# Graph network: max-aggregated edge messages, then basis-weighted relational sums

A Trainium2 kernel in raw Bass, and a series of changes to it. Each change is traced through the code, then its result is given.

The first phase streams node features in chunks through VectorE moments, ScalarE normalisation and TensorE transposes and projections, and stores the projected rows to `p_tab`. An edge phase then gathers rows by index on the GpSimd queue, runs a small edge network on TensorE and ScalarE, and takes running maxima per destination with a VectorE scan; bf16 marks prepared in `work`, another name for `aggT`, tell the scan where destinations change. Further windows are handled by `move_windows`, and a node update writes `h2_tab`. `sum_edges` gathers `h2_tab`, builds one-hot selections scaled by basis coefficients on VectorE, sums them in PSUM with TensorE, and ScalarE copies the sums out. Each engine runs its own stream, ordered by named semaphores that count by 16 for a DMA and by 1 for a compute instruction.

## The inputs

The reference program's inputs, by name, type and shape:

~~~text
x: float32 [12500, 128]
src: int32 [400000]
dst: int32 [400000]
edge_type_8: int32 [400000]
edge_weight: float32 [400000]
L0_gnn_W1: float32 [257, 128]
L0_gnn_b1: float32 [128]
L0_gnn_W2: float32 [128, 128]
L0_gnn_b2: float32 [128]
L0_gnn_U1: float32 [256, 128]
L0_gnn_c1: float32 [128]
L0_gnn_U2: float32 [128, 128]
L0_gnn_c2: float32 [128]
L1_gnn_weight: float32 [4, 128, 128]
L1_gnn_w_comp: float32 [8, 4]
L1_gnn_root_weight: float32 [128, 128]
L1_gnn_bias: float32 [128]
~~~

## The kernel

This version passes the check below. Parts that the changes do not touch are left out, as marked.

~~~python
import concourse.bass as bass
from concourse import mybir
from contextlib import ExitStack
P = 128
GT = 4
GE = GT * P
GPI = 8
TPI = GT * GPI
PPI = GPI // 2
TURN = 2 * GPI
BATCH = 4
AHEAD = 12
HOT = 2
LOGW = 6
W = 1 << LOGW
GPL = 16
LEAD = 4
PPL = GPL // 2
QUAD = 2
BANKS = 4
OCT = 4
BEHIND = 11
# ... lines 23 to 25 left out
def there(k):
    return not (isinstance(k, int) and k < 0)
def gnn(nc, x, dst, first, last, src_cols, dst_cols, next_cols, type_cols, w, W1, b1, W2, b2, U1, c1, U2, c2,
        basis, comp_t, root, bias, out, n_real):
    fp32, bf16, i32 = mybir.dt.float32, mybir.dt.bfloat16, mybir.dt.int32
    ALU, ACT, AX = mybir.AluOpType, mybir.ActivationFunctionType, mybir.AxisListType
    NP, D = x.shape
    NT = NP // P
    ET = src_cols.shape[1]
    EP = ET * P
    ITERS = ET // TPI
    NGRP = ITERS * GPI
    NPAIR = NGRP // 2
    NB, _, _ = basis.shape
    NR = comp_t.shape[1]
    CH = 7
    NCH = NT // CH
    CW = CH * P
    CA = 4 * P
    MP = 112
    MG = NGRP // MP
    HALF = 2 * GE
    EPS = 1e-5
    LOW = 3.0e38
    FAR = 2.0 ** 20
    assert NT % (2 * CH) == 0 and 7 * MG * GE // 2 <= NP and NGRP % MP == 0 and D == P and ITERS >= 3 and NCH >= 8
    p_tab = nc.dram_tensor("p_tab", (NP, D), fp32).ap()
    q_tab = nc.dram_tensor("q_tab", (NP + W, D), fp32).ap()
    h2_tab = nc.dram_tensor("h2_tab", (NP, D), fp32).ap()
    marks = nc.dram_tensor("marks", (2, EP), bf16).ap()
    relc_tab = nc.dram_tensor("relc_tab", (P, ET), bf16).ap()
# ... lines 57 to 62 left out
    def sem(name):
        return ctx.enter_context(nc.semaphore(name))
    def tensors(stack, tag=""):
        def sb(name, shape, dt):
            return stack.enter_context(nc.sbuf_tensor(name + tag, shape, dt))
        def ps(name, shape):
            return stack.enter_context(nc.psum_tensor(name + tag, shape, fp32))
        return sb, ps
    def row(v):
        return v.rearrange("(a n) -> a n", a=1)
    def col(v):
        return v.rearrange("(n a) -> n a", a=1)
# ... lines 75 to 85 left out
    def sweep(eng, step):
# ... lines 87 to 89 left out
            for s in range(TURN):
                step(i, s)
        for s in range(TURN):
            step(NGRP // TURN - 1, s)
    def marks_memory(work):
        n = MG * GE
        dI, pI = work[:, 0:n + 1].bitcast(i32), work[:, n:2 * n].bitcast(i32)
        b16 = work[:, 2 * n:2 * n + 3 * n // 2].bitcast(bf16)
        return dI, pI, b16[:, 0:n], b16[:, n:2 * n], b16[:, 2 * n:3 * n]
    def marks_sync(sp, m, base_b):
        dI, pI, cont, lowm, relb = m
        rows = dst[0:EP].rearrange("(p e) -> p e", p=MP)
        sp.dma_start(dI[0:MP, 1:MG * GE + 1], dst[1:EP + 1].rearrange("(p e) -> p e", p=MP)).then_inc(dst_loaded, 16)
        sp.dma_start(dI[0:MP, 0:1], rows[:, 0:1], allow_slow_non_contiguous=True).then_inc(prev_loaded, 16)
        sp.dma_start(base_b[:, :], first.partition_broadcast(P)).then_inc(base_loaded, 16)
    def marks_sync_store(sp, m, wide=False):
        dI, pI, cont, lowm, relb = m
        sp.wait_ge(mark_step, 4 if wide else 3)
        sp.dma_start(marks[0, :].rearrange("(p e) -> p e", p=MP), relb[0:MP, :]).then_inc(marks_stored, 16)
        sp.dma_start(marks[1, :].rearrange("(p e) -> p e", p=MP), lowm[0:MP, :]).then_inc(marks_stored, 16)
    def marks_sync_cols(sp, m):
        dI, pI, cont, lowm, relb = m
        sp.dma_start(dI[:, 0:ET], dst_cols).then_inc(cols_loaded, 16)
        sp.dma_start(pI[:, 0:ET], next_cols).then_inc(next_loaded, 16)
    def marks_sync_end(sp, relc):
        sp.wait_ge(cols_step, 2)
        sp.dma_start(relc_tab, relc).then_inc(relc_stored, 16)
        sp.wait_ge(marks_stored, 32)
        sp.wait_ge(relc_stored, 16)
    def marks_vector(dve, m, wide=False):
        dL = m[0][0:MP, :]
        cont, lowm, relb = (v[0:MP, :] for v in m[2:5])
        dI, pI = dL[:, 1:MG * GE + 1], dL[:, 0:MG * GE]
        g3 = lambda v: v.rearrange("p (g e) -> p g e", e=GE)
        base = g3(dI)[:, :, 0:1].to_broadcast([MP, MG, GE])
        dve.wait_ge(dst_loaded, 16)
        dve.wait_ge(prev_loaded, 16)
        nc.vector.tensor_tensor(cont, dI, pI, ALU.is_equal).then_inc(mark_step, 1)
        dve.wait_ge(mark_step, 1)
        nc.vector.tensor_scalar(lowm, cont, -1.0, LOW, ALU.add, ALU.mult).then_inc(mark_step, 1)
        dve.wait_ge(shift_set, 1)
        nc.vector.scalar_tensor_tensor(out=g3(relb), in0=g3(dI), scalar=shift[0:MP, 0:1], in1=base,
                                       op0=ALU.add, op1=ALU.subtract).then_inc(mark_step, 1)
        if wide:
            dve.wait_ge(mark_step, 2)
            last = g3(dI)[:, :, GE - 1:GE].to_broadcast([MP, MG, GE])
            nc.vector.tensor_tensor(g3(cont), g3(dI), last, ALU.not_equal).then_inc(wide_step, 1)
            dve.wait_ge(wide_step, 1)
            nc.vector.tensor_scalar(cont, cont, FAR, W - 0.5, ALU.mult, ALU.add).then_inc(wide_step, 1)
            dve.wait_ge(wide_step, 2)
            dve.wait_ge(mark_step, 3)
            nc.vector.tensor_tensor(relb, relb, cont, ALU.min).then_inc(mark_step, 1)
    def marks_vector_places(dve, m, base_b, relc):
        dcol, ncol = m[0][:, 0:ET], m[1][:, 0:ET]
        islast = m[2][:, 0:ET]
        g3 = lambda v: v.rearrange("p (g t) -> p g t", t=GT)
        dve.wait_ge(cols_loaded, 16)
        dve.wait_ge(next_loaded, 16)
        dve.wait_ge(base_loaded, 16)
        nc.vector.tensor_tensor(islast, dcol, ncol, ALU.not_equal).then_inc(cols_step, 1)
        nc.vector.scalar_tensor_tensor(out=g3(relc), in0=g3(dcol), scalar=shift[:, 0:1],
                                       in1=base_b[:, :].unsqueeze(2).to_broadcast([P, NGRP, GT]),
                                       op0=ALU.add, op1=ALU.subtract).then_inc(cols_step, 1)
    def marks_vector_lasts(dve, m, relc, relL):
        dve.wait_ge(cols_step, 2)
        nc.vector.scalar_tensor_tensor(out=relL[:, :], in0=relc, scalar=1.0, in1=m[2][:, 0:ET],
                                       op0=ALU.add, op1=ALU.mult).then_inc(cols_step, 1)
        dve.wait_ge(cols_step, 3)
        nc.vector.tensor_scalar(relL[:, :], relL[:, :], -1.0, None, ALU.add).then_inc(cols_step, 1)
        dve.wait_ge(cols_step, 4)
    with ctx:
        keep, _ = tensors(ctx)
        aggT = keep("aggT", [P, NP + W], fp32)
        ident = keep("ident", [P, P], fp32)
        idx0 = keep("idx0", [P, ET], i32)
        win = keep("win", [1, NGRP], i32)
        lane = keep("lane", [P, W], fp32)
        pidx = keep("pidx", [P, 1], fp32)
        shift = keep("shift", [P, 1], fp32)
        npass = keep("npass", [1, 1], i32)
        work = aggT
        dst_loaded = sem("dst_loaded")
        prev_loaded = sem("prev_loaded")
        base_loaded = sem("base_loaded")
        cols_loaded = sem("cols_loaded")
        next_loaded = sem("next_loaded")
# ... lines 176 to 187 left out
        with ExitStack() as ph:
            sb, ps = tensors(ph)
            FIRST = 6
# ... lines 191 to 220 left out
            with nc.Block() as block:
                @block.sync
                def _(sp):
                    def load(k):
                        sp.dma_start(xa[:, k * CH:(k + 1) * CH, :], x_rows[:, k * CH:(k + 1) * CH, :]).then_inc(x_loaded[k], 16)
                    load(0)
                    sp.dma_start(w1a[:, :], W1[0:D, :]).then_inc(w1_loaded, 16)
                    for k in range(1, FIRST):
                        load(k)
                    sp.dma_start(win[:, :], row(first)).then_inc(win_loaded, 16)
                    for k in range(NCH):
                        if k + FIRST < NCH:
                            load(k + FIRST)
                        if k + FIRST == NCH:
                            sp.dma_start(idx0[:, :], src_cols).then_inc(idx_loaded, 16)
                        sp.wait_ge(p_copied, k + 1)
                        sp.dma_start(p_rows[:, k * CH:(k + 1) * CH, :],
                                     pr[:, k % 2, :].rearrange("p (t d) -> p t d", t=CH)).then_inc(p_stored[k % 2], 16)
                    sp.wait_ge(idx_loaded, 16)
                    sp.wait_ge(win_loaded, 16)
                    for u in range(2):
                        sp.wait_ge(p_stored[u], 16 * (NCH // 2))
                @block.gpsimd
                def _(pool):
                    pool.memset(ident[:, :], 0.0).then_inc(ident_zeroed, 1)
                    pool.wait_ge(ident_zeroed, 1)
                    pool.affine_select(out=ident[:, :], in_=ident[:, :], compare_op=ALU.not_equal, fill=1.0,
                                       base=0, pattern=[[-1, P]], channel_multiplier=1).then_inc(ident_ready, 1)
                    pool.iota(lane[:, :], pattern=[[1, W]], base=0, channel_multiplier=0,
                              allow_small_or_imprecise_dtypes=True)
                    pool.iota(pidx[:, :], pattern=[[0, 1]], base=0, channel_multiplier=1,
                              allow_small_or_imprecise_dtypes=True)
                    pool.memset(shift[:, :], 0.0).then_inc(shift_set, 1)
                @block.scalar
                def _(act):
                    act.wait_ge(eps_ready, 1)
                    def deviation(k):
                        act.wait_ge(moments_done, k + 1)
                        nc.scalar.activation(std[:, k % 2, :], mv[:, k % 2, :, 1], ACT.Sqrt, bias=epsc[:, 0:1], scale=1.0).then_inc(std_done, 1)
                    def norm(k):
                        act.wait_ge(scaled, k + 1)
                        if k >= 2:
                            act.wait_ge(h_transposed, k - 1)
                        for t in range(CH):
                            ins = nc.scalar.activation(hn[:, k % 2, t, :], xa[:, k * CH + t, :], ACT.Relu,
                                                       bias=nmr[:, k % 2, t:t + 1], scale=rstd[:, k % 2, t:t + 1])
                        ins.then_inc(normed, 1)
                    def keep(k):
                        act.wait_ge(h_transposed, k + 1)
                        nc.scalar.activation(hT[:, k * CW:(k + 1) * CW], psH[:, k % 2, 0:CW], ACT.Copy).then_inc(h_kept, 1)
                    deviation(0)
                    for k in range(NCH):
                        if k + 1 < NCH:
                            deviation(k + 1)
                        norm(k)
                        if k >= 1:
                            keep(k - 1)
                    keep(NCH - 1)
                @block.tensor
                def _(pe):
                    pe.wait_ge(ident_ready, 1)
                    pe.wait_ge(w1_loaded, 16)
                    def turn(k):
                        pe.wait_ge(normed, k + 1)
                        if k >= 2:
                            pe.wait_ge(h_kept, k - 1)
                        for t in range(CH):
                            ins = nc.tensor.transpose(psH[:, k % 2, t * P:(t + 1) * P], hn[:, k % 2, t, :], ident[:, :])
                        ins.then_inc(h_transposed, 1)
                    def project(k):
                        pe.wait_ge(h_kept, k + 1)
                        if k >= 2:
                            pe.wait_ge(p_copied, k - 1)
                        for t in range(CH):
                            a = k * CW + t * P
                            ins = nc.tensor.matmul(psP[:, k % 2, t * P:(t + 1) * P], hT[:, a:a + P], w1a[:, :], start=True, stop=True)
                        ins.then_inc(p_done, 1)
                    for k in range(NCH):
                        turn(k)
                        if k >= 1:
                            project(k - 1)
                    project(NCH - 1)
                @block.vector
                def _(dve):
                    nc.vector.memset(epsc[:, :], EPS).then_inc(eps_ready, 1)
                    def moments(k):
                        dve.wait_ge(x_loaded[k], 16)
                        for t in range(CH):
                            ins = nc.vector.bn_stats(stat[:, k % 2, t, :], xa[:, k * CH + t, :])
                        ins.then_inc(stats_done, 1)
                        dve.wait_ge(stats_done, k + 1)
                        for t in range(CH):
                            ins = nc.vector.bn_aggr(mv[:, k % 2, t, :], stat[:, k % 2, t, :])
                        ins.then_inc(moments_done, 1)
                    def scale(k):
                        dve.wait_ge(std_done, k + 1)
                        if k >= 2:
                            dve.wait_ge(normed, k - 1)
                        nc.vector.reciprocal(rstd[:, k % 2, :], std[:, k % 2, :]).then_inc(rstd_done, 1)
                        dve.wait_ge(rstd_done, k + 1)
                        dve.wait_ge(moments_done, k + 1)
                        nc.vector.scalar_tensor_tensor(out=nmr[:, k % 2, :], in0=mv[:, k % 2, :, 0], scalar=-1.0, in1=rstd[:, k % 2, :],
                                                       op0=ALU.mult, op1=ALU.mult).then_inc(scaled, 1)
                    def copy(k):
                        dve.wait_ge(p_done, k + 1)
                        if k >= 2:
                            dve.wait_ge(p_stored[k % 2], 16 * (k // 2))
                        nc.vector.tensor_copy(pr[:, k % 2, :], psP[:, k % 2, 0:CW]).then_inc(p_copied, 1)
                    moments(0)
                    moments(1)
                    for k in range(NCH):
                        scale(k)
                        if k >= 2:
                            copy(k - 2)
                        if k + 2 < NCH:
                            moments(k + 2)
                    copy(NCH - 2)
                    copy(NCH - 1)
        consts_loaded = sem("consts_loaded")
        w1c_loaded = sem("w1c_loaded")
        agg_zeroed = sem("agg_zeroed")
        idx_ready = sem("idx_ready")
        gathered = [sem(f"gathered{n}") for n in range(GPI)]
        places_loaded = [sem(f"places_loaded{n}") for n in range(GPI // 2)]
        masks_loaded = [sem(f"masks_loaded{n}") for n in range(GPI // 2)]
# ... lines 346 to 371 left out
                def _(pool):
                    pool.dma_reset()
                    for s in sems:
                        pool.sem_clear(s)
        def max_edges(tag, again, wide=False):
            WQ = W + wide
            with ExitStack() as ph:
                sb, ps = tensors(ph, tag)
                G = sb("G", [P, GPI, GT, D], fp32)
                Qw = sb("Qw", [WQ + 1, GPI, D], fp32)
                oh = sb("oh", [WQ + 1, GPI, GE], fp32)
                Z = sb("Z", [P, 2, GE], fp32)
                R = sb("R", [P, 2, GE], fp32)
                O = sb("O", [P, 2, GE], fp32)
                E = sb("E", [P, 2, GT, W], fp32)
                pl = sb("pl", [WQ, GPI // 2, HALF], bf16)
                mk = sb("mk", [P, GPI // 2, HALF], bf16)
                idxs = sb("idxs", [P, TURN, GT], i32)
                assert NGRP % TURN == 0
                w2 = sb("w2", [P, D], fp32)
                b1c = sb("b1c", [P, 1], fp32)
                b2b = sb("b2b", [P, D], fp32)
                place = sb("place", [P, 1], fp32)
                if wide:
                    tail = sb("tail", [1, NGRP], i32)
                psZ = ps("psZ", [P, 2, GE])
                psM = ps("psM", [P, 2, GE])
                psB = ps("psB", [P, 2, GE])
                psE = ps("psE", [P, 2, GE])
                opening = not again and not wide
                if opening:
                    w1b = sb("w1b", [P, D], fp32)
                    zrow = sb("zrow", [W, D], fp32)
                    relc = sb("relc", [P, ET], bf16)
                    base_b = sb("base_b", [P, NGRP], i32)
                    ends = sb("ends", [1, NGRP], i32)
                    m = marks_memory(work[:, :])
                    qrow = [flat(Z[:, :, :])[:, 0:CW], flat(O[:, :, :])[:, 0:CW]]
                    psQ = [flat(psM[:, :, :]), flat(psB[:, :, :])]
                with nc.Block() as block:
                    @block.sync
                    def _(sp):
                        if opening:
                            sp.dma_start(w1b[:, :], W1[D:2 * D, :]).then_inc(w1b_loaded, 16)
                            marks_sync(sp, m, base_b)
                            sp.dma_start(ends[:, :], row(last)).then_inc(lasts_loaded, 16)
                            marks_sync_store(sp, m)
                            marks_sync_cols(sp, m)
                            sp.wait_ge(pad_zeroed, 1)
                            sp.dma_start(q_tab[NP:NP + W, :], zrow[:, :]).then_inc(pad_stored, 16)
                        for s in range(GPI):
                            sp.dma_start(Qw[WQ:WQ + 1, s, :], W1[2 * D:2 * D + 1, :]).then_inc(w1c_loaded, 16)
                        sp.dma_start(w2[:, :], W2).then_inc(consts_loaded, 16)
                        sp.dma_start(b1c[:, :], col(b1)).then_inc(consts_loaded, 16)
                        sp.dma_start(b2b[:, :], b2.partition_broadcast(P)).then_inc(consts_loaded, 16)
                        if wide:
                            sp.dma_start(tail[:, :], row(last)).then_inc(tail_loaded, 16)
# ... lines 429 to 434 left out
                        def step(i, s):
# ... lines 436 to 444 left out
                            if s % 2 == 0:
                                h = r // 2
                                sp.dma_start(oh[WQ:WQ + 1, r:r + 2, :].rearrange("p a e -> p (a e)"),
                                             row(w)[:, bass.ds(k * GE, HALF)]).then_inc(rows_loaded[h], 16)
                                if there(k - GPI):
                                    sp.wait_ge(scanned, k - GPI + 3)
# ... lines 451 to 459 left out
                    def _(pool):
                        if opening:
                            pool.memset(zrow[:, :], 0.0).then_inc(pad_zeroed, 1)
                        def step(i, s):
                            k, r = TURN * i + s, s % GPI
                            if s % BATCH == 0:
                                pool.wait_ge(idx_ready, TURN // BATCH * i + s // BATCH + 1)
                                pool.nop(nofuse=True)
                            if there(k - GPI):
                                pool.wait_ge(z_done, k - GPI + 1)
                                pool.nop(nofuse=True)
                            for j in range(GT):
                                pool.indirect_dma_start(G[:, r, j, :], None, p_tab,
                                                        bass.IndirectOffsetOnAxis(ap=idxs[:, s, j:j + 1], axis=0)
                                                        ).then_inc(gathered[r], 16)
                        sweep(pool, step)
# ... lines 476 to 531 left out
                    def _(act):
                        if opening:
                            for k in range(NCH):
                                act.wait_ge(q_done, k + 1)
                                if k >= 2:
                                    act.wait_ge(q_stored[k % 2], 16 * (k // 2))
                                nc.scalar.activation(qrow[k % 2], psQ[k % 2][:, 0:CW], ACT.Copy).then_inc(q_copied, 1)
                                act.wait_ge(q_copied, k + 1)
                                act.dma_start(q_rows[:, k * CH:(k + 1) * CH, :],
                                              qrow[k % 2].rearrange("p (t d) -> p t d", t=CH)).then_inc(q_stored[k % 2], 16)
                            for u in range(2):
                                act.wait_ge(q_stored[u], 16 * (NCH // 2))
                        act.wait_ge(consts_loaded, 48)
                        def step(i, s):
                            k, b = TURN * i + s, s % 2
                            act.wait_ge(z_done, k + 1)
                            if there(k - 2):
                                act.wait_ge(msg_done, k - 1)
                            nc.scalar.activation(Z[:, b, :], psZ[:, b, :], ACT.Relu, bias=b1c[:, 0:1]).then_inc(relu_done, 1)
                        sweep(act, step)
                    @block.vector
                    def _(dve):
# ... lines 554 to 569 left out
                        def scan(i, s):
# ... lines 571 to 576 left out
                            nc.vector.tensor_tensor_scan(R[:, b, :], mk[:, r // 2, b * GE:(b + 1) * GE], psM[:, b, :],
                                                         R[:, 1 - b, GE - 1:GE], ALU.add, ALU.max).then_inc(scanned, 1)
                        def picks(k, b):
                            dve.wait_ge(back_done, k + 1)
# ... lines 581 to 639 left out
        def move_windows(tag, relL=None, wide=False):
            with ExitStack() as ph:
                sb, _ = tensors(ph, tag)
                if relL is None:
                    spare = hT
                    relL = sb("relLm", [P, ET], bf16)
                else:
                    spare = sb("spare", [P, 7 * MG * GE // 2], fp32)
                relc = sb("relcm", [P, ET], bf16)
                base_b = sb("basem", [P, NGRP], i32)
                m = marks_memory(spare[:, :])
                with nc.Block() as block:
                    @block.sync
                    def _(sp):
                        marks_sync(sp, m, base_b)
                        marks_sync_store(sp, m, wide)
                        marks_sync_cols(sp, m)
                        marks_sync_end(sp, relc[:, :])
                    @block.vector
                    def _(dve):
                        step = 0 if wide else W
                        nc.vector.tensor_scalar(win[0:1, :], win[0:1, :], float(step), float(NP), ALU.add, ALU.min).then_inc(win_moved, 1)
                        nc.vector.tensor_scalar(shift[:, :], shift[:, :], -float(step), None, ALU.add).then_inc(shift_set, 1)
                        marks_vector(dve, m, wide)
                        marks_vector_places(dve, m, base_b, relc[:, :])
                        marks_vector_lasts(dve, m, relc[:, :], relL)
        def enter():
# ... lines 667 to 685 left out
        with ExitStack() as ph:
# ... lines 687 to 731 left out
            with nc.Block() as block:
                @block.sync
                def _(sp):
                    for to, frm in loads:
                        sp.dma_start(to, frm).then_inc(wts_loaded, 16)
                    sp.dma_start(xa[:, 0:2 * CH, :], x_rows[:, 0:2 * CH, :]).then_inc(x_first, 16)
                    sp.dma_start(xa[:, 2 * CH:NT, :], x_rows[:, 2 * CH:NT, :]).then_inc(x_again, 16)
                    def step(i, u):
                        k = 2 * i + u
                        sp.wait_ge(h2_rowed, k + 1)
                        sp.dma_start(h2_rows[:, bass.ds(k * CH, CH), :],
                                     hr2[:, u, :].rearrange("p (t d) -> p t d", t=CH)).then_inc(h2_stored[u], 16)
                    pairs(sp, step)
                    for u in range(2):
                        sp.wait_ge(h2_stored[u], 16 * (NCH // 2))
# ... lines 747 to 834 left out
                def _(dve):
# ... lines 836 to 839 left out
                    def update(k, u):
# ... lines 841 to 843 left out
                        dve.wait_ge(x1_added, k + 1)
                        nc.vector.tensor_tensor(xc, xc, c2b[:, :].unsqueeze(1).to_broadcast([P, CH, D]), ALU.add).then_inc(x1_done, 1)
                        dve.wait_ge(x1_done, k + 1)
                        dve.nop(nofuse=True)
                        nc.vector.tensor_reduce(xsum2[:, :], xc, AX.X, ALU.add).then_inc(xsum2_done, 1)
                        dve.wait_ge(xsum2_done, k + 1)
                        if there(k - 2):
                            dve.wait_ge(h2_transposed, k - 1)
                            dve.wait_ge(h2_rowed, k - 1)
                        nc.vector.scalar_tensor_tensor(out=hn2[:, u, :, :], in0=xsum2[:, :].unsqueeze(2).to_broadcast([P, CH, D]),
                                                       scalar=-1.0 / D, in1=xc, op0=ALU.mult, op1=ALU.add).then_inc(centered2, 1)
                    def scale(k, u):
                        dve.wait_ge(std2_done, k + 1)
                        nc.vector.reciprocal(rs2[:, :], std2[:, :]).then_inc(rs2_done, 1)
                        dve.wait_ge(rs2_done, k + 1)
                        nc.vector.tensor_tensor(hn2[:, u, :, :], hn2[:, u, :, :], rs2[:, :].unsqueeze(2).to_broadcast([P, CH, D]),
                                                ALU.mult).then_inc(normed2, 1)
                    def variance(k):
                        dve.wait_ge(squared2, k + 1)
                        nc.vector.tensor_reduce(xvar2[:, :], sq2[:, :].rearrange("p (t d) -> p t d", t=CH), AX.X,
                                                ALU.add).then_inc(xvar2_done, 1)
                    def step(i, u):
                        k = 2 * i + u
                        update(k, u)
                        if there(k - 1):
                            scale(k - 1, 1 - u)
                        variance(k)
                        if isinstance(k, int) and k == 1:
                            dve.wait_ge(x_again, 16)
                    pairs(dve, step)
                    scale(NCH - 1, 1)
        l1_consts = sem("l1_consts")
        l1_iota = sem("l1_iota")
        kinds_loaded = [sem(f"kinds_loaded{n}") for n in range(2)]
        l1_idx_ready = sem("l1_idx_ready")
        l1_gathered = [sem(f"l1_gathered{n}") for n in range(PPL)]
        types_hot = sem("types_hot")
        coef_step = sem("coef_step")
        hot_ready = sem("hot_ready")
        sel_ready = sem("sel_ready")
        pair_done = sem("pair_done")
        sums_copied = sem("sums_copied")
        l1_added = sem("l1_added")
        sum_sems = [l1_consts, l1_iota, *kinds_loaded, l1_idx_ready, *l1_gathered, types_hot, coef_step, hot_ready, sel_ready, pair_done,
                    sums_copied, l1_added]
        def sum_edges(tag):
            with ExitStack() as ph:
                sb, ps = tensors(ph, tag)
                L1I = NGRP // GPL
                GN, SN = GPL * GT * D, 2 * 2 * GT * NB * W
                NOCT = NPAIR // OCT
                assert NGRP % GPL == 0 and L1I >= 3 and GN + SN <= NT * P
                G = hT[:, 0:GN].rearrange("p (s j d) -> p s j d", s=GPL, j=GT)
                S = [hT[:, GN:GN + SN].rearrange("p (c t b w) -> p c t b w", c=2, t=2 * GT, b=NB),
                     sb("S", [P, 2, 2 * GT, NB, W], fp32)]
                def rounds(eng, step, lead=1):
                    for i in range(lead):
# ... lines 901 to 905 left out
                    for q in range(PPL):
                        step(L1I - 1, q)
                typ = sb("typ", [P, 2, TPI], i32)
                relc = sb("relc1", [P, 2, TPI], bf16)
                V = sb("V", [P, NB, D], fp32)
                compb = sb("compb", [P, NB, NR], fp32)
                rel_no = sb("rel_no", [P, NR], fp32)
                thot = sb("thot", [P, TPI, NR], fp32)
                tprod = sb("tprod", [P, TPI, NB, NR], fp32)
                coef = sb("coef", [P, TPI, NB], fp32)
                hot = sb("hot", [P, 2, 2 * GT, W], fp32)
                A = sb("A", [P, 2, NB, OCT, 2 * W], fp32)
                idxs = sb("idxs1", [P, GPL, GT], i32)
                psA = ps("psA1", [P, BANKS, 2 * NB * W])
                psV = ps("psV1", [P, 2, OCT * 2 * W])
                with nc.Block() as block:
                    @block.sync
                    def _(sp):
                        sp.dma_start(V[:, :, :], basis.rearrange("b i o -> i b o")).then_inc(l1_consts, 16)
                        for b in range(NB):
                            sp.dma_start(compb[:, b, :], comp_t[b, :].partition_broadcast(P)).then_inc(l1_consts, 16)
                        def step(i, q):
                            if q % OCT == 0:
                                c, n = q // OCT, 2 * i + q // OCT
                                if there(n - 2):
                                    sp.wait_ge(hot_ready, OCT * (n - 2) + OCT)
                                    sp.nop(nofuse=True)
                                sp.dma_start(typ[:, c, :], type_cols[:, bass.ds(n * TPI, TPI)]).then_inc(kinds_loaded[c], 16)
                                sp.dma_start(relc[:, c, :], relc_tab[:, bass.ds(n * TPI, TPI)]).then_inc(kinds_loaded[c], 16)
                        rounds(sp, step)
                    @block.gpsimd
                    def _(pool):
                        pool.iota(rel_no[:, :], pattern=[[1, NR]], base=0, channel_multiplier=0,
                                  allow_small_or_imprecise_dtypes=True).then_inc(l1_iota, 1)
                        def step(i, q):
                            p = PPL * i + q
                            if q % QUAD == 0:
                                pool.wait_ge(l1_idx_ready, (PPL // QUAD) * i + q // QUAD + 1)
                                pool.nop(nofuse=True)
                            if there(p - PPL):
                                pool.wait_ge(pair_done, p - PPL + 1)
                                pool.nop(nofuse=True)
                            for s in range(2 * q, 2 * q + 2):
                                for j in range(GT):
                                    pool.indirect_dma_start(G[:, s, j, :], None, h2_tab,
                                                            bass.IndirectOffsetOnAxis(ap=idxs[:, s, j:j + 1], axis=0)
                                                            ).then_inc(l1_gathered[q], 16)
                        rounds(pool, step)
                    @block.tensor
                    def _(pe):
                        pe.wait_ge(l1_consts, 16 * (NB + 1))
                        def sums(i, q):
                            p, b = PPL * i + q, q % BANKS
                            if there(p - BANKS):
                                pe.wait_ge(sums_copied, p - BANKS + 1)
                            pe.wait_ge(sel_ready, p + 1)
                            pe.wait_ge(l1_gathered[q], 16 * 2 * GT * (i + 1))
                            for u in range(2):
                                for j in range(GT):
# ... lines 965 to 968 left out
                        def bases(c):
                            for n in range(NB):
                                ins = nc.tensor.matmul(psV[:, c, :], V[:, n, :], A[:, c, n, :, :].rearrange("p o w -> p (o w)"),
                                                       start=n == 0, stop=n == NB - 1)
                            return ins
                        def step(i, q):
                            p = PPL * i + q
                            ins = sums(i, q)
                            if q % OCT == OCT - 1 and there(p - 2 * OCT + 1):
                                ins = bases((q // OCT + 1) % 2)
                            ins.then_inc(pair_done, 1)
                        rounds(pe, step)
                        pe.wait_ge(sums_copied, NPAIR)
                        pe.wait_ge(l1_added, 2 * OCT * (NOCT - 2))
                        bases((NOCT - 1) % 2).then_inc(pair_done, 1)
                    @block.scalar
                    def _(act):
                        def step(i, q):
                            p = PPL * i + q
                            act.wait_ge(pair_done, p + 1)
                            nc.scalar.activation(A[:, q // OCT, :, q % OCT, :].rearrange("p b (u w) -> p b u w", u=2),
                                                 psA[:, q % BANKS, :].rearrange("p (u b w) -> p b u w", u=2, b=NB),
                                                 ACT.Copy).then_inc(sums_copied, 1)
                        rounds(act, step)
                    @block.vector
                    def _(dve):
                        dve.wait_ge(l1_consts, 16 * (NB + 1))
                        dve.wait_ge(l1_iota, 1)
                        def indices(i, q):
                            p = PPL * i + q
                            if there(p - PPL):
                                for n in range(q, q + QUAD):
                                    dve.wait_ge(l1_gathered[n], 16 * 2 * GT * i)
                            dve.nop(nofuse=True)
                            nc.vector.tensor_copy(idxs[:, 2 * q:2 * (q + QUAD), :].rearrange("p s j -> p (s j)"),
                                                  idx0[:, bass.ds(p * 2 * GT, QUAD * 2 * GT)]).then_inc(l1_idx_ready, 1)
                        def coefs(i, c):
                            n = 2 * i + c
                            dve.wait_ge(kinds_loaded[c], 32 * (i + 1))
                            nc.vector.tensor_tensor(thot[:, :, :], typ[:, c, :].unsqueeze(2).to_broadcast([P, TPI, NR]),
                                                    rel_no[:, :].unsqueeze(1).to_broadcast([P, TPI, NR]),
                                                    ALU.is_equal).then_inc(types_hot, 1)
                            dve.wait_ge(types_hot, n + 1)
                            for b in range(NB):
                                ins = nc.vector.tensor_tensor(tprod[:, :, b, :], thot[:, :, :],
                                                              compb[:, b, :].unsqueeze(1).to_broadcast([P, TPI, NR]), ALU.mult)
                            ins.then_inc(coef_step, 1)
                            dve.wait_ge(coef_step, 2 * n + 1)
                            nc.vector.tensor_reduce(coef[:, :, :], tprod[:, :, :, :], AX.X, ALU.add).then_inc(coef_step, 1)
                        def select(i, q):
                            p = PPL * i + q
                            c, t = q // PPI, q % PPI * 2 * GT
                            if there(p - 2):
                                dve.wait_ge(sel_ready, p - 1)
                            nc.vector.tensor_tensor(hot[:, q % 2, :, :], lane[:, :].unsqueeze(1).to_broadcast([P, 2 * GT, W]),
                                                    relc[:, c, t:t + 2 * GT].unsqueeze(2).to_broadcast([P, 2 * GT, W]),
                                                    ALU.is_equal).then_inc(hot_ready, 1)
                            dve.wait_ge(hot_ready, p + 1)
                            dve.wait_ge(coef_step, 2 * (2 * i + c) + 2)
                            if there(p - 4):
                                dve.wait_ge(pair_done, p - 3)
                            for u in range(2):
                                a = u * GT
                                ins = nc.vector.tensor_tensor(S[q // 2 % 2][:, q % 2, a:a + GT, :, :],
                                                              hot[:, q % 2, a:a + GT, :].unsqueeze(2).to_broadcast([P, GT, NB, W]),
                                                              coef[:, t + a:t + a + GT, :].unsqueeze(3).to_broadcast([P, GT, NB, W]),
                                                              ALU.mult)
                            ins.then_inc(sel_ready, 1)
                        def add(k, o, g):
                            dve.wait_ge(pair_done, OCT * (o + 2))
                            after(dve, l1_added, k)
                            dve.nop(nofuse=True)
# ... lines 1041 to 1046 left out
                        def step(i, q):
                            p = PPL * i + q
                            if q % QUAD == 0 and not (isinstance(p, int) and p + LEAD >= NPAIR):
                                indices(i + (q + LEAD) // PPL, (q + LEAD) % PPL)
                            if q % PPI == 0:
# ... lines 1052 to 1058 left out
                        for k in range(2 * (NPAIR - BEHIND), NGRP):
                            if k // 8 == NOCT - 1:
                                dve.wait_ge(pair_done, NPAIR + 1)
                            add(k, min(k // 8, NOCT - 2), k)
        win_reset = sem("win_reset")
        more = passes()
        with nc.If(more > 1):
            enter()
            clear(mark_sems)
            with nc.Block() as block:
                @block.sync
                def _(sp):
                    sp.dma_start(win[:, :], row(first)).then_inc(win_reset, 16)
                @block.vector
                def _(dve):
                    dve.wait_ge(win_reset, 16)
                    nc.vector.tensor_scalar(win[0:1, :], win[0:1, :], -float(W), None, ALU.add).then_inc(win_moved, 1)
                    nc.vector.memset(shift[:, :], float(W)).then_inc(win_moved, 1)
# ... lines 1077 to 1097 left out
                def _(act):
                    def step(i, u):
                        k = 2 * i + u
                        if there(k - 2):
                            act.wait_ge(ra_transposed, k - 1)
                        nc.scalar.activation(ra[:, u, :], aggT[:, bass.ds(k * CW, CW)], ACT.Relu).then_inc(ra_done, 1)
                    pairs(act, step)
                @block.tensor
                def _(pe):
                    def step(i, u):
                        k = 2 * i + u
                        pe.wait_ge(ra_done, k + 1)
                        if there(k - 2):
                            pe.wait_ge(x2_done, k - 1)
                        for t in range(CH):
                            ins = nc.tensor.transpose(psT[:, u, t * P:(t + 1) * P], ra[:, u, t * P:(t + 1) * P], ident[:, :])
                        ins.then_inc(ra_transposed, 1)
                    pairs(pe, step)
                @block.vector
                def _(dve):
                    def step(i, u):
                        k = 2 * i + u
                        dve.wait_ge(ra_transposed, k + 1)
                        xc = xa[:, bass.ds(k * CH, CH), :]
                        nc.vector.tensor_tensor(xc, psT[:, u, 0:CW].rearrange("p (t d) -> p t d", t=CH), xc, ALU.add).then_inc(x2_done, 1)
                    pairs(dve, step)
                @block.sync
                def _(sp):
                    def step(i, u):
                        k = 2 * i + u
                        sp.wait_ge(x2_done, k + 1)
                        sp.dma_start(out_rows[:, bass.ds(k * CH, CH), :], xa[:, bass.ds(k * CH, CH), :]).then_inc(out_stored, 16)
                    pairs(sp, step)
                    sp.wait_ge(out_stored, 16 * NCH)
_INS = ['x', 'dst', 'first', 'last', 'src_cols', 'dst_cols', 'next_cols', 'type_cols', 'w', 'W1', 'b1', 'W2', 'b2', 'U1', 'c1',
        'U2', 'c2', 'basis', 'comp_t', 'root', 'bias']
def kernel(x, src, dst, edge_type_8, edge_weight, L0_gnn_W1, L0_gnn_b1, L0_gnn_W2, L0_gnn_b2, L0_gnn_U1, L0_gnn_c1,
# ... lines 1135 to 1159 left out
    for name in _INS:
        a = np.ascontiguousarray(ins[name])
        arrays[f"in_{name}"] = a
        args.append(nc.dram_tensor(f"in_{name}", a.shape, mybir.dt.from_np(a.dtype), kind="ExternalInput").ap())
    args.append(nc.dram_tensor("out_x", (n_pad, d), mybir.dt.float32, kind="ExternalOutput").ap())
# ... lines 1165 to 1168 left out
~~~

## The check

Each version is built for the chip and then run in the instruction-level simulator with its race detector on. The run must end, and the outputs must be finite and agree with the reference within bounds. A version can fail by a data race (a PSUM bank conflict among them), a semaphore race, a deadlock, NaN or inf, wrong values, a read of memory that it has not written, or a refusal by the build. The simulator fills memory that was never written with NaN and refuses most reads of bytes that still belong to an earlier tile.

## Change 1, to the kernel above

This one passes the check and is taken as given; some later changes start from it.

~~~diff
--- before.py
+++ after.py
@@ -874,6 +874,7 @@
                     scale(NCH - 1, 1)
         l1_consts = sem("l1_consts")
         l1_iota = sem("l1_iota")
+        consts_kept = sem("consts_kept")
         kinds_loaded = [sem(f"kinds_loaded{n}") for n in range(2)]
         l1_idx_ready = sem("l1_idx_ready")
         l1_gathered = [sem(f"l1_gathered{n}") for n in range(PPL)]
@@ -884,7 +885,7 @@
         pair_done = sem("pair_done")
         sums_copied = sem("sums_copied")
         l1_added = sem("l1_added")
-        sum_sems = [l1_consts, l1_iota, *kinds_loaded, l1_idx_ready, *l1_gathered, types_hot, coef_step, hot_ready, sel_ready, pair_done,
+        sum_sems = [l1_consts, l1_iota, consts_kept, *kinds_loaded, l1_idx_ready, *l1_gathered, types_hot, coef_step, hot_ready, sel_ready, pair_done,
                     sums_copied, l1_added]
         def sum_edges(tag):
             with ExitStack() as ph:
~~~

## Change 2, on top of change 1

~~~diff
--- before.py
+++ after.py
@@ -913,12 +913,18 @@
                 rel_no = sb("rel_no", [P, NR], fp32)
                 thot = sb("thot", [P, TPI, NR], fp32)
                 tprod = sb("tprod", [P, TPI, NB, NR], fp32)
-                coef = sb("coef", [P, TPI, NB], fp32)
                 hot = sb("hot", [P, 2, 2 * GT, W], fp32)
                 A = sb("A", [P, 2, NB, OCT, 2 * W], fp32)
                 idxs = sb("idxs1", [P, GPL, GT], i32)
                 psA = ps("psA1", [P, BANKS, 2 * NB * W])
                 psV = ps("psV1", [P, 2, OCT * 2 * W])
+                psK = ps("psK1", [P, GE])
+                psC = ps("psC1", [P, GE])
+                assert W + NR + NB * NR <= GE and TPI * NB <= GE
+                laneP = psK[:, 0:W]
+                rel_noP = psK[:, W:W + NR]
+                compP = psK[:, W + NR:W + NR + NB * NR].rearrange("p (b r) -> p b r", b=NB)
+                coef = psC[:, 0:TPI * NB].rearrange("p (t b) -> p t b", b=NB)
                 with nc.Block() as block:
                     @block.sync
                     def _(sp):
@@ -1012,7 +1018,7 @@
                             dve.wait_ge(types_hot, n + 1)
                             for b in range(NB):
                                 ins = nc.vector.tensor_tensor(tprod[:, :, b, :], thot[:, :, :],
-                                                              compb[:, b, :].unsqueeze(1).to_broadcast([P, TPI, NR]), ALU.mult)
+                                                              compP[:, b, :].unsqueeze(1).to_broadcast([P, TPI, NR]), ALU.mult)
                             ins.then_inc(coef_step, 1)
                             dve.wait_ge(coef_step, 2 * n + 1)
                             nc.vector.tensor_reduce(coef[:, :, :], tprod[:, :, :, :], AX.X, ALU.add).then_inc(coef_step, 1)
~~~

The change places `coef` in the PSUM tensor `psC`, adds `psK` with three views, and makes the `tprod` multiply read `compP` instead of `compb`. Two things are to be checked: whether `compP` holds the values of `compb` before the first `tprod` multiply reads it, and whether `psA`, `psV`, `psK` and `psC` together fit in the eight PSUM banks.

`psK` is a name that this diff introduces, so every instruction that touches it stands in the diff. The diff gives it three views, `laneP`, `rel_noP` and `compP`, and one user: the `tprod` multiply, whose second input is now `compP[:, b, :]`. The values of `comp_t` still arrive in `compb`, through the NB loads that raise `l1_consts`. The vector stream's wait for `16 * (NB + 1)` covers those SBUF bytes and nothing in PSUM.

So at the first `coefs` call, once `types_hot` reaches 1, the multiply reads columns from `W + NR` = 64 + NR of `psK`, and nothing in `sum_edges` has filled them.

As for the banks, `psV` is two rows of 4 · 2 · 64 = 512 fp32, and `psK` and `psC` are 512 fp32 each. That is four banks, with the other four left for the `BANKS` = 4 rows of `psA`; this place does not decide. The multiply consumes PSUM bytes that were never written for `psK`, and on a chip `coef` would be built from leftovers.

Verdict: it reads memory that it has not written, or goes out of bounds.

Result: the version read memory that it had not written, or went out of bounds.

~~~text
RuntimeError: Attempt to read data for psum tensor psK1 (id: 21) accessed memory that's potentially conflicting with
  - psR (line 69, 
~~~

## Change 3, on top of change 1

~~~diff
--- before.py
+++ after.py
@@ -96,21 +96,25 @@
         dI, pI = work[:, 0:n + 1].bitcast(i32), work[:, n:2 * n].bitcast(i32)
         b16 = work[:, 2 * n:2 * n + 3 * n // 2].bitcast(bf16)
         return dI, pI, b16[:, 0:n], b16[:, n:2 * n], b16[:, 2 * n:3 * n]
-    def marks_sync(sp, m, base_b):
+    def marks_sync_rows(sp, m):
         dI, pI, cont, lowm, relb = m
         rows = dst[0:EP].rearrange("(p e) -> p e", p=MP)
         sp.dma_start(dI[0:MP, 1:MG * GE + 1], dst[1:EP + 1].rearrange("(p e) -> p e", p=MP)).then_inc(dst_loaded, 16)
         sp.dma_start(dI[0:MP, 0:1], rows[:, 0:1], allow_slow_non_contiguous=True).then_inc(prev_loaded, 16)
+    def marks_sync(sp, m, base_b):
+        marks_sync_rows(sp, m)
         sp.dma_start(base_b[:, :], first.partition_broadcast(P)).then_inc(base_loaded, 16)
     def marks_sync_store(sp, m, wide=False):
         dI, pI, cont, lowm, relb = m
         sp.wait_ge(mark_step, 4 if wide else 3)
         sp.dma_start(marks[0, :].rearrange("(p e) -> p e", p=MP), relb[0:MP, :]).then_inc(marks_stored, 16)
         sp.dma_start(marks[1, :].rearrange("(p e) -> p e", p=MP), lowm[0:MP, :]).then_inc(marks_stored, 16)
+    def marks_sync_next(sp, m):
+        dI, pI, cont, lowm, relb = m
+        sp.dma_start(pI[:, 1:ET + 1], next_cols).then_inc(next_loaded, 16)
     def marks_sync_cols(sp, m):
         dI, pI, cont, lowm, relb = m
         sp.dma_start(dI[:, 0:ET], dst_cols).then_inc(cols_loaded, 16)
-        sp.dma_start(pI[:, 0:ET], next_cols).then_inc(next_loaded, 16)
     def marks_sync_end(sp, relc):
         sp.wait_ge(cols_step, 2)
         sp.dma_start(relc_tab, relc).then_inc(relc_stored, 16)
@@ -140,7 +144,7 @@
             dve.wait_ge(mark_step, 3)
             nc.vector.tensor_tensor(relb, relb, cont, ALU.min).then_inc(mark_step, 1)
     def marks_vector_places(dve, m, base_b, relc):
-        dcol, ncol = m[0][:, 0:ET], m[1][:, 0:ET]
+        dcol, ncol = m[0][:, 0:ET], m[1][:, 1:ET + 1]
         islast = m[2][:, 0:ET]
         g3 = lambda v: v.rearrange("p (g t) -> p g t", t=GT)
         dve.wait_ge(cols_loaded, 16)
@@ -233,6 +237,8 @@
                             load(k + FIRST)
                         if k + FIRST == NCH:
                             sp.dma_start(idx0[:, :], src_cols).then_inc(idx_loaded, 16)
+                            marks_sync_rows(sp, marks_memory(work[:, :]))
+                            marks_sync_next(sp, marks_memory(work[:, :]))
                         sp.wait_ge(p_copied, k + 1)
                         sp.dma_start(p_rows[:, k * CH:(k + 1) * CH, :],
                                      pr[:, k % 2, :].rearrange("p (t d) -> p t d", t=CH)).then_inc(p_stored[k % 2], 16)
@@ -330,10 +336,10 @@
                     moments(1)
                     for k in range(NCH):
                         scale(k)
+                        if k + 2 < NCH:
+                            moments(k + 2)
                         if k >= 2:
                             copy(k - 2)
-                        if k + 2 < NCH:
-                            moments(k + 2)
                     copy(NCH - 2)
                     copy(NCH - 1)
         consts_loaded = sem("consts_loaded")
@@ -913,12 +919,18 @@
                 rel_no = sb("rel_no", [P, NR], fp32)
                 thot = sb("thot", [P, TPI, NR], fp32)
                 tprod = sb("tprod", [P, TPI, NB, NR], fp32)
-                coef = sb("coef", [P, TPI, NB], fp32)
                 hot = sb("hot", [P, 2, 2 * GT, W], fp32)
                 A = sb("A", [P, 2, NB, OCT, 2 * W], fp32)
                 idxs = sb("idxs1", [P, GPL, GT], i32)
                 psA = ps("psA1", [P, BANKS, 2 * NB * W])
                 psV = ps("psV1", [P, 2, OCT * 2 * W])
+                psK = ps("psK1", [P, GE])
+                psC = ps("psC1", [P, GE])
+                assert W + NR + NB * NR <= GE and TPI * NB <= GE
+                laneP = psK[:, 0:W]
+                rel_noP = psK[:, W:W + NR]
+                compP = psK[:, W + NR:W + NR + NB * NR].rearrange("p (b r) -> p b r", b=NB)
+                coef = psC[:, 0:TPI * NB].rearrange("p (t b) -> p t b", b=NB)
                 with nc.Block() as block:
                     @block.sync
                     def _(sp):
@@ -995,6 +1007,10 @@
                     def _(dve):
                         dve.wait_ge(l1_consts, 16 * (NB + 1))
                         dve.wait_ge(l1_iota, 1)
+                        nc.vector.tensor_copy(laneP, lane[:, :]).then_inc(consts_kept, 1)
+                        nc.vector.tensor_copy(rel_noP, rel_no[:, :]).then_inc(consts_kept, 1)
+                        nc.vector.tensor_copy(compP, compb[:, :, :]).then_inc(consts_kept, 1)
+                        dve.wait_ge(consts_kept, 3)
                         def indices(i, q):
                             p = PPL * i + q
                             if there(p - PPL):
@@ -1007,12 +1023,12 @@
                             n = 2 * i + c
                             dve.wait_ge(kinds_loaded[c], 32 * (i + 1))
                             nc.vector.tensor_tensor(thot[:, :, :], typ[:, c, :].unsqueeze(2).to_broadcast([P, TPI, NR]),
-                                                    rel_no[:, :].unsqueeze(1).to_broadcast([P, TPI, NR]),
+                                                    rel_noP.unsqueeze(1).to_broadcast([P, TPI, NR]),
                                                     ALU.is_equal).then_inc(types_hot, 1)
                             dve.wait_ge(types_hot, n + 1)
                             for b in range(NB):
                                 ins = nc.vector.tensor_tensor(tprod[:, :, b, :], thot[:, :, :],
-                                                              compb[:, b, :].unsqueeze(1).to_broadcast([P, TPI, NR]), ALU.mult)
+                                                              compP[:, b, :].unsqueeze(1).to_broadcast([P, TPI, NR]), ALU.mult)
                             ins.then_inc(coef_step, 1)
                             dve.wait_ge(coef_step, 2 * n + 1)
                             nc.vector.tensor_reduce(coef[:, :, :], tprod[:, :, :, :], AX.X, ALU.add).then_inc(coef_step, 1)
@@ -1021,7 +1037,7 @@
                             c, t = q // PPI, q % PPI * 2 * GT
                             if there(p - 2):
                                 dve.wait_ge(sel_ready, p - 1)
-                            nc.vector.tensor_tensor(hot[:, q % 2, :, :], lane[:, :].unsqueeze(1).to_broadcast([P, 2 * GT, W]),
+                            nc.vector.tensor_tensor(hot[:, q % 2, :, :], laneP.unsqueeze(1).to_broadcast([P, 2 * GT, W]),
                                                     relc[:, c, t:t + 2 * GT].unsqueeze(2).to_broadcast([P, 2 * GT, W]),
                                                     ALU.is_equal).then_inc(hot_ready, 1)
                             dve.wait_ge(hot_ready, p + 1)
~~~

The change issues the row and `next_cols` loads during the first phase, moves `next_cols` one column along `pI`, reorders `moments` and `copy`, and keeps constants and `coef` in PSUM. Two things are to be checked: whether no load rewrites `dI` after `dst_loaded` and `prev_loaded` have released `marks_vector`, and whether every wait on `next_loaded`, in `move_windows` too, has a load that raises it.

The first phase now calls `marks_sync_rows(sp, marks_memory(work[:, :]))`, which fills `dI[0:MP, 1:MG * GE + 1]` and column 0 and raises `dst_loaded` and `prev_loaded` by 16 each. In the opening pass `m = marks_memory(work[:, :])` names the same bytes of `aggT`, and the sync stream still calls `marks_sync(sp, m, base_b)`, which calls `marks_sync_rows` again. Each semaphore now climbs to 32, but `marks_vector` waits for 16.

The early loads alone satisfy that wait. The `ALU.is_equal` instruction can then read `dI` while the second load is writing it, with no line ordering the two. The data are equal there, but `mark_step` can also reach 3 early, so `marks_sync_cols` writes `dst_cols` into columns that the second row load may still overwrite.

For `next_loaded`, `move_windows` calls nothing that loads `next_cols`, yet `marks_vector_places` reads `ncol` there. That second fault comes later, since the opening pass runs before any window moves. The kernel races on `aggT`.

Verdict: it fails with a data race.

Result: the version failed with a data race.

~~~text
RaceCondition: Single-core race (core 0)
READ(aggT) without proper synchronization with prior op WRITE(aggT) that updates dst_loaded to 32, but this READ only waited on dst_loaded >= 16. The prior op is SDMA packets on HWDGE queue of SP (qSPDynamicHW) engines 0,1,2,3,4,5,6,7,8,9,10,11,12,13,14,15 (#35 on engine 0).
Prior Instruction I-918 :  SP DMACopy out=[dt.int32@aggT_set+1:[[12608, 112], [1, 3584]]] in=[dt.int32@in_dst_set+1:[[3584, 112], [1, 3584]]] queue=qSPDynamicHW mode=Copy oob_is_err=True cce_op=AluOpType.bypass single_packet=False ant_dge_precooked=True  update:S[dst_loaded]+=16
[cut]
~~~

## Change 4, on top of change 1

This one passes the check and is taken as given; later changes start from it.

~~~diff
--- before.py
+++ after.py
@@ -913,12 +913,18 @@
                 rel_no = sb("rel_no", [P, NR], fp32)
                 thot = sb("thot", [P, TPI, NR], fp32)
                 tprod = sb("tprod", [P, TPI, NB, NR], fp32)
-                coef = sb("coef", [P, TPI, NB], fp32)
                 hot = sb("hot", [P, 2, 2 * GT, W], fp32)
                 A = sb("A", [P, 2, NB, OCT, 2 * W], fp32)
                 idxs = sb("idxs1", [P, GPL, GT], i32)
                 psA = ps("psA1", [P, BANKS, 2 * NB * W])
                 psV = ps("psV1", [P, 2, OCT * 2 * W])
+                psK = ps("psK1", [P, GE])
+                psC = ps("psC1", [P, GE])
+                assert W + NR + NB * NR <= GE and TPI * NB <= GE
+                laneP = psK[:, 0:W]
+                rel_noP = psK[:, W:W + NR]
+                compP = psK[:, W + NR:W + NR + NB * NR].rearrange("p (b r) -> p b r", b=NB)
+                coef = psC[:, 0:TPI * NB].rearrange("p (t b) -> p t b", b=NB)
                 with nc.Block() as block:
                     @block.sync
                     def _(sp):
@@ -995,6 +1001,10 @@
                     def _(dve):
                         dve.wait_ge(l1_consts, 16 * (NB + 1))
                         dve.wait_ge(l1_iota, 1)
+                        nc.vector.tensor_copy(laneP, lane[:, :]).then_inc(consts_kept, 1)
+                        nc.vector.tensor_copy(rel_noP, rel_no[:, :]).then_inc(consts_kept, 1)
+                        nc.vector.tensor_copy(compP, compb[:, :, :]).then_inc(consts_kept, 1)
+                        dve.wait_ge(consts_kept, 3)
                         def indices(i, q):
                             p = PPL * i + q
                             if there(p - PPL):
@@ -1007,12 +1017,12 @@
                             n = 2 * i + c
                             dve.wait_ge(kinds_loaded[c], 32 * (i + 1))
                             nc.vector.tensor_tensor(thot[:, :, :], typ[:, c, :].unsqueeze(2).to_broadcast([P, TPI, NR]),
-                                                    rel_no[:, :].unsqueeze(1).to_broadcast([P, TPI, NR]),
+                                                    rel_noP.unsqueeze(1).to_broadcast([P, TPI, NR]),
                                                     ALU.is_equal).then_inc(types_hot, 1)
                             dve.wait_ge(types_hot, n + 1)
                             for b in range(NB):
                                 ins = nc.vector.tensor_tensor(tprod[:, :, b, :], thot[:, :, :],
-                                                              compb[:, b, :].unsqueeze(1).to_broadcast([P, TPI, NR]), ALU.mult)
+                                                              compP[:, b, :].unsqueeze(1).to_broadcast([P, TPI, NR]), ALU.mult)
                             ins.then_inc(coef_step, 1)
                             dve.wait_ge(coef_step, 2 * n + 1)
                             nc.vector.tensor_reduce(coef[:, :, :], tprod[:, :, :, :], AX.X, ALU.add).then_inc(coef_step, 1)
@@ -1021,7 +1031,7 @@
                             c, t = q // PPI, q % PPI * 2 * GT
                             if there(p - 2):
                                 dve.wait_ge(sel_ready, p - 1)
-                            nc.vector.tensor_tensor(hot[:, q % 2, :, :], lane[:, :].unsqueeze(1).to_broadcast([P, 2 * GT, W]),
+                            nc.vector.tensor_tensor(hot[:, q % 2, :, :], laneP.unsqueeze(1).to_broadcast([P, 2 * GT, W]),
                                                     relc[:, c, t:t + 2 * GT].unsqueeze(2).to_broadcast([P, 2 * GT, W]),
                                                     ALU.is_equal).then_inc(hot_ready, 1)
                             dve.wait_ge(hot_ready, p + 1)
~~~

## Change 5, on top of change 4

~~~diff
--- before.py
+++ after.py
@@ -96,21 +96,25 @@
         dI, pI = work[:, 0:n + 1].bitcast(i32), work[:, n:2 * n].bitcast(i32)
         b16 = work[:, 2 * n:2 * n + 3 * n // 2].bitcast(bf16)
         return dI, pI, b16[:, 0:n], b16[:, n:2 * n], b16[:, 2 * n:3 * n]
-    def marks_sync(sp, m, base_b):
+    def marks_sync_rows(sp, m):
         dI, pI, cont, lowm, relb = m
         rows = dst[0:EP].rearrange("(p e) -> p e", p=MP)
         sp.dma_start(dI[0:MP, 1:MG * GE + 1], dst[1:EP + 1].rearrange("(p e) -> p e", p=MP)).then_inc(dst_loaded, 16)
         sp.dma_start(dI[0:MP, 0:1], rows[:, 0:1], allow_slow_non_contiguous=True).then_inc(prev_loaded, 16)
+    def marks_sync(sp, m, base_b):
+        marks_sync_rows(sp, m)
         sp.dma_start(base_b[:, :], first.partition_broadcast(P)).then_inc(base_loaded, 16)
     def marks_sync_store(sp, m, wide=False):
         dI, pI, cont, lowm, relb = m
         sp.wait_ge(mark_step, 4 if wide else 3)
         sp.dma_start(marks[0, :].rearrange("(p e) -> p e", p=MP), relb[0:MP, :]).then_inc(marks_stored, 16)
         sp.dma_start(marks[1, :].rearrange("(p e) -> p e", p=MP), lowm[0:MP, :]).then_inc(marks_stored, 16)
+    def marks_sync_next(sp, m):
+        dI, pI, cont, lowm, relb = m
+        sp.dma_start(pI[:, 1:ET + 1], next_cols).then_inc(next_loaded, 16)
     def marks_sync_cols(sp, m):
         dI, pI, cont, lowm, relb = m
         sp.dma_start(dI[:, 0:ET], dst_cols).then_inc(cols_loaded, 16)
-        sp.dma_start(pI[:, 0:ET], next_cols).then_inc(next_loaded, 16)
     def marks_sync_end(sp, relc):
         sp.wait_ge(cols_step, 2)
         sp.dma_start(relc_tab, relc).then_inc(relc_stored, 16)
@@ -140,7 +144,7 @@
             dve.wait_ge(mark_step, 3)
             nc.vector.tensor_tensor(relb, relb, cont, ALU.min).then_inc(mark_step, 1)
     def marks_vector_places(dve, m, base_b, relc):
-        dcol, ncol = m[0][:, 0:ET], m[1][:, 0:ET]
+        dcol, ncol = m[0][:, 0:ET], m[1][:, 1:ET + 1]
         islast = m[2][:, 0:ET]
         g3 = lambda v: v.rearrange("p (g t) -> p g t", t=GT)
         dve.wait_ge(cols_loaded, 16)
@@ -233,6 +237,8 @@
                             load(k + FIRST)
                         if k + FIRST == NCH:
                             sp.dma_start(idx0[:, :], src_cols).then_inc(idx_loaded, 16)
+                            marks_sync_rows(sp, marks_memory(work[:, :]))
+                            marks_sync_next(sp, marks_memory(work[:, :]))
                         sp.wait_ge(p_copied, k + 1)
                         sp.dma_start(p_rows[:, k * CH:(k + 1) * CH, :],
                                      pr[:, k % 2, :].rearrange("p (t d) -> p t d", t=CH)).then_inc(p_stored[k % 2], 16)
@@ -330,10 +336,10 @@
                     moments(1)
                     for k in range(NCH):
                         scale(k)
+                        if k + 2 < NCH:
+                            moments(k + 2)
                         if k >= 2:
                             copy(k - 2)
-                        if k + 2 < NCH:
-                            moments(k + 2)
                     copy(NCH - 2)
                     copy(NCH - 1)
         consts_loaded = sem("consts_loaded")
@@ -413,7 +419,7 @@
                     def _(sp):
                         if opening:
                             sp.dma_start(w1b[:, :], W1[D:2 * D, :]).then_inc(w1b_loaded, 16)
-                            marks_sync(sp, m, base_b)
+                            sp.dma_start(base_b[:, :], first.partition_broadcast(P)).then_inc(base_loaded, 16)
                             sp.dma_start(ends[:, :], row(last)).then_inc(lasts_loaded, 16)
                             marks_sync_store(sp, m)
                             marks_sync_cols(sp, m)
@@ -653,6 +659,7 @@
                     def _(sp):
                         marks_sync(sp, m, base_b)
                         marks_sync_store(sp, m, wide)
+                        marks_sync_next(sp, m)
                         marks_sync_cols(sp, m)
                         marks_sync_end(sp, relc[:, :])
                     @block.vector
~~~

The change issues the row and `next_cols` loads during the first phase, moves `next_cols` to `pI[:, 1:ET + 1]`, and runs `moments(k + 2)` before `copy(k - 2)`. Two things are to be checked: whether the bytes of `pI[:, 1:ET + 1]` are disjoint from those of `dI` that `marks_sync_rows` fills, and whether `work` is free of other users when the early loads land.

With n = MG * GE, `marks_memory` makes `dI` columns 0 to n of `work` and `pI` columns n to 2n - 1, so column n is in both. `marks_sync_rows` fills columns 0 to n. `next_cols` goes to columns n + 1 to n + ET, where ET = 4 · NGRP = 448 · MG and n = 512 · MG. The two sets are disjoint, and `ncol` reads the shifted columns.

The five streams of the first phase are printed whole and, apart from the new loads, name neither `work` nor `aggT`. The opening pass keeps only the `base_b` load of `marks_sync`, so `dst_loaded`, `prev_loaded` and `next_loaded` each receive 16 once, and the marks code waits for 16 before reading. In `move_windows`, `marks_sync_next` issues the load that `marks_sync_cols` lost.

In the reorder, `moments(k + 2)` rewrites `mv[:, k % 2]` after `scale(k)` has waited on `std_done`, so ScalarE has read it. By then `copy(k - 3)` has brought `p_copied` to k - 2, which lets SP issue `load(k + 4)`; chunk k + 2 is already under way.

Verdict: it passes the check.

Result: the version passed the check.
